# A change to a kernel

A Trainium2 kernel in raw Bass. Each change is traced through the code before it is run; then its result is given, and at the end why.

## The inputs

From the reference program:

~~~python
kernel_name = 'mk_conv_preact_d2_conv_nchw96_7a4a91'
~~~

The reference program's inputs, by name, type and shape:

~~~text
x: float32 [2, 96, 256, 256]
L0_conv_norm1_w: float32 [96]
L0_conv_norm1_b: float32 [96]
L0_conv_wq: float32 [96, 64]
L0_conv_wk: float32 [96, 64]
L0_conv_wv: float32 [96, 96]
L0_conv_wproj: float32 [96, 96]
L0_conv_norm2_w: float32 [96]
L0_conv_norm2_b: float32 [96]
L0_conv_fc1_w: float32 [96, 192]
L0_conv_fc1_b: float32 [192]
L0_conv_dw_w: float32 [192, 1, 5, 5]
L0_conv_dw_b: float32 [192]
L0_conv_fc2_w: float32 [192, 96]
L0_conv_fc2_b: float32 [96]
L1_conv_f_w: float32 [96, 96]
L1_conv_f_b: float32 [96]
L1_conv_v_w: float32 [96, 96]
L1_conv_v_b: float32 [96]
L1_conv_proj_w: float32 [96, 96]
L1_conv_proj_b: float32 [96]
L1_conv_sim_alpha: float32 [1]
L1_conv_sim_beta: float32 [1]
~~~

## The kernel

This version passes the check below. Parts that the changes do not touch are left out, as marked.

~~~python
from contextlib import ExitStack
import numpy as np
import concourse.bass as bass
from concourse import mybir
F32 = mybir.dt.float32
BF16 = mybir.dt.bfloat16
ALU = mybir.AluOpType
ACT = mybir.ActivationFunctionType
AX = mybir.AxisListType
B, C, H, W = 2, 96, 256, 256
PS, STEP = 16, 14
NWIN = 19
LAST = H - PS
HEADS, DQ, DV = 4, 16, 24
TOK = PS * PS
# ... lines 16 to 25 left out
def constants():
# ... lines 27 to 36 left out
    line = np.ones((4, PS), np.float32)
# ... lines 38 to 99 left out
def attention_setup(nc, p, t):
    with ExitStack() as ctx:
# ... lines 102 to 120 left out
        def _(pool):
            pool.memset(t["wproj_heads"][:], 0.0).then_inc(cleared, 1)
# ... lines 123 to 126 left out
        def _(sp):
# ... lines 128 to 135 left out
            for h in range(HEADS):
                sp.dma_start(t["wproj_heads"][32 * h:32 * h + DV, :], p["wproj"][h * DV:(h + 1) * DV, :]).then_inc(loaded, 16)
# ... lines 138 to 207 left out
        psum = ctx.enter_context(nc.psum_tensor("ln_ps", [128, 8, 512], F32))
# ... lines 209 to 255 left out
                    m.then_inc(var_done, 1)
                if stats:
                    pe.wait_ge(x_loaded[u], 8 * (k - u) + 16)
                for c in range(NCK):
                    if stats:
                        if c >= 3:
                            pe.wait_ge(cs_done, BASE + base + (c - 2))
                        pe.matmul(psum[0:C, c % 3, :], t["cen_w"][:, b, :], xin[:, u, c * CK:(c + 1) * CK], start=True, stop=True).then_inc(cen_done, 1)
                        if c >= 1:
                            variance(c - 1)
                    if products:
                        if c == 0:
                            pe.wait_ge(rs_done, BASE + k)
                        pe.wait_ge(z_done, BASE + was + (c - 3))
                        for s in range(CK // 128):
                            m = pe.matmul(psum[0:C, 4 + c % 4, 128 * s:128 * s + 128],
                                          rs[:, 4 * c + s:4 * c + s + 1].to_broadcast([128, C]), t["eye"][:], start=True, stop=True)
                        m.then_inc(bc_done, 1)
                if stats:
                    variance(NCK - 1)
                    pe.wait_ge(cs_done, BASE + base + NCK)
            steps(pe, step)
        @block.scalar
        def _(act):
            def step(u, b, r, k, stats, products):
                if not stats:
                    return
                base = k * NCK
                for c in range(NCK):
                    if c % (NCK // 2) == 0:
                        act.wait_ge(stored[u][c // (NCK // 2)], 8 * (k - u))
                    act.wait_ge(cen_done, BASE + base + (c + 1))
                    act.activation(z[:, u, c * CK:(c + 1) * CK], psum[0:C, c % 3, :], ACT.Identity, bias=t["cen_shift"][:, b:b + 1]).then_inc(cs_done, 1)
                act.wait_ge(var_done, BASE + base + NCK)
                act.activation(sd[:], psum[:, 3, 0:NT], ACT.Sqrt, bias=t["eps5"][:]).then_inc(sd_done, 1)
            steps(act, step)
        @block.vector
        def _(dve):
            def step(u, b, r, k, stats, products):
                base, was = k * NCK, (k - 1) * NCK
                for c in range(NCK):
                    if stats:
                        dve.wait_ge(cs_done, BASE + base + (c + 1))
                        dve.wait_ge(var_done, BASE + base + (c - 1))
                        zc = z[:, u, c * CK:(c + 1) * CK]
                        dve.tensor_tensor(sq[:, c % 2, :], zc, zc, ALU.mult).then_inc(sq_done, 1)
                    if products:
                        dve.wait_ge(bc_done, BASE + was + (c + 1))
                        zc = z[:, 1 - u, c * CK:(c + 1) * CK]
                        dve.tensor_tensor(zc, psum[0:C, 4 + c % 4, :], zc, ALU.mult).then_inc(z_done, 1)
                if stats:
                    dve.wait_ge(sd_done, BASE + k + 1)
                    dve.wait_ge(bc_done, BASE + base)
                    dve.reciprocal(rs[:], sd[:]).then_inc(rs_done, 1)
            steps(dve, step)
def attention(nc, x, yln, x2, vdr, tdr, t, batches=B, bands=NWIN):
    VC = 32
    NB = batches * bands
    NW = NB * NWIN
    YP = 8
    CK = W * PS // YP
    with ExitStack() as ctx:
        def sb(name, shape, dt=F32):
            return ctx.enter_context(nc.sbuf_tensor("at_" + name, shape, dt))
        def sem(name):
            return ctx.enter_context(nc.semaphore("at_" + name))
        rows_in = sb("rows_in", [C, PS * W])
        y = sb("y", [C + 1, 2, W * PS])
        acc = sb("acc", [C, 2, PS * W])
        packed = sb("packed", [128, 2, 2 * CK])
        q = sb("q", [128, 2, W * PS])
        k = sb("k", [128, 2, W * PS])
        qaug = sb("qaug", [128, 2, TOK])
        mz = sb("mz", [128, 2, 2, 128], BF16)
        vaug = sb("vaug", [128, 2, 2, HEADS, VC])
        E = sb("E", [128, 2, HEADS, 2 * TOK])
        turned = sb("turned", [128, 2, TOK])
        rden = sb("rden", [128, 2, 8])
        share = sb("share", [128, 2, 8])
        on = sb("on", [128, 2, TOK])
# ... lines 336 to 342 stand in the diff
        y_loaded, y_turned = sem("y_loaded"), sem("y_turned")
        spread = [sem(f"spread{i}") for i in range(2)]
        qk_done, v_done, s1_done, t_done, s2_done, pv_done, proj_done = (
            sem(s) for s in ("qk_done", "v_done", "s1_done", "t_done", "s2_done", "pv_done", "proj_done"))
        qk_out, v_out, exp_done, pr_out = sem("qk_out"), sem("v_out"), sem("exp_done"), sem("pr_out")
        max_done, qaug_done, turned_done, rden_done, ot_done = (
            sem(s) for s in ("max_done", "qaug_done", "turned_done", "rden_done", "ot_done"))
        share_done, on_done, added, scaled, carried = (sem(s) for s in ("share_done", "on_done", "added", "scaled", "carried"))
        block = ctx.enter_context(nc.Block())
        TRANSFERS = 2 * HEADS
        def at(w):
            return LAST if w == NWIN - 1 else w * STEP
        def where(m):
            return m // NWIN, m % NWIN
        def window(a, s, w):
            return a[:, s, :].rearrange("p (r c) -> p r c", c=W)[:, :, at(w):at(w) + PS]
        def tokens(w, first=0, count=TOK):
            return slice(PS * at(w) + first, PS * at(w) + first + count)
        def kind(w):
            return 0 if w == 0 else 1 if w < NWIN - 2 else 2 if w == NWIN - 2 else 3
        def fresh(n):
            r = n % NWIN
            return range(0, 8) if r == 0 else range(1, 8) if r < NWIN - 1 else range(7, 8)
        def pieces(n):
            return sum(len(fresh(i)) for i in range(n + 1))
        def carries(n):
            return n + 1 - (n // NWIN + 1)
        def rows_of(a, n, first, count):
            b, r = n // NWIN, n % NWIN
            return a[b, :, at(r) + first:at(r) + first + count, :].rearrange("c r w -> c (r w)")
        def chunk_at(n):
            nb, w = where(n)
            return (nb + 1, w - 5) if n < NW and nb + 1 < NB and 5 <= w < 5 + YP else None
        @block.sync
        def _(sp):
            def load_y(n):
                if n:
                    sp.wait_ge(y_turned, YP * n)
                sp.dma_start(rows_in[:], rows_of(yln, n, 0, PS)).then_inc(y_loaded, 16)
            def load_x(n):
                first = 2 * fresh(n)[0]
                sp.dma_start(acc[:, n % 2, first * W:], rows_of(x, n, first, PS - first)).then_inc(x_loaded[n % 2], 16)
            def spread_heads(n, i):
                pair = n * (YP // 2) + i
                sp.wait_ge(qk_out, 2 * pair + 2)
                if i == 0 and n >= 2:
                    sp.wait_ge(s2_done, NWIN * (n - 1))
                cols = slice(2 * CK * i, 2 * CK * (i + 1))
                for z, to in enumerate((q, k)):
                    for h in range(HEADS):
                        sp.dma_start(to[32 * h:32 * h + DQ, n % 2, cols],
                                     packed[64 * z + DQ * h:64 * z + DQ * h + DQ, pair % 2, :]).then_inc(spread[pair % 2], 16)
            PER_BAND = -(-128 // (NB - 2))
            def unroll_taps(first, count):
                for i in range(first, min(first + count, 128)):
                    half, row, e = i // 64, i // 2 % BLK, i % 2
                    start = 2 * (BLK - 1 - row)
                    src = vdr[2 * half + e].rearrange("c a b u e -> (c a b) (u e)")[:, start:start + 2 * BLK]
                    sp.dma_start(tdr[i].rearrange("c (a j) -> (c a) j", j=2 * BLK), src).then_inc(unrolled, 16)
            load_y(0)
            load_x(0)
            load_x(1)
            load_y(1)
            sp.wait_ge(filled, 6)
            for i in range(YP // 2):
                spread_heads(0, i)
            for n in range(NB + 1):
                if n + 1 < NB:
                    spread_heads(n + 1, 0)
                if n >= 1:
                    r = (n - 1) % NWIN
                    sp.wait_ge(added, NWIN * n)
                    rows = STEP if r < NWIN - 2 else 2 if r == NWIN - 2 else PS
                    sp.dma_start(rows_of(x2, n - 1, 0, rows), acc[:, (n - 1) % 2, 0:rows * W]).then_inc(stored, 16)
                if n + 1 < NB:
                    spread_heads(n + 1, 1)
                    spread_heads(n + 1, 2)
                if n >= 1:
                    sp.wait_ge(stored, 16 * n)
                    if n + 1 < NB:
# ... lines 423 to 431 left out
            sp.wait_ge(unrolled, 16 * 128)
        @block.gpsimd
        def _(pool):
            pool.memset(vaug[:], 1.0).then_inc(filled, 1)
            pool.memset(mz[:], 0.0).then_inc(filled, 1)
            pool.memset(q[:], 0.0).then_inc(filled, 1)
            def turn_columns(n, piece):
                if piece == 0:
                    pool.wait_ge(y_loaded, 16 * (n + 1))
                    if n >= 2:
                        pool.wait_ge(v_done, NWIN * (n - 1))
                cols = slice(piece * (W // YP), (piece + 1) * (W // YP))
                pool.tensor_copy(y[0:C, n % 2, :].rearrange("p (c r) -> p c r", r=PS)[:, cols, :],
                                 rows_in[:].rearrange("p (r c) -> p c r", c=W)[:, cols, :]).then_inc(y_turned, 1)
            def scale(n, piece):
                b = n // NWIN
                rows = acc[:, n % 2, piece * 2 * W:(piece + 1) * 2 * W]
                pool.wait_ge(x_loaded[n % 2], 16 * (n // 2 + 1))
                pool.tensor_scalar(rows, rows, t["gn_scale"][:, b:b + 1], t["out_shift"][:, b:b + 1], ALU.mult, ALU.add).then_inc(scaled, 1)
            def normalise(m):
                s = m % 2
                n, w = where(m)
                pool.wait_ge(rden_done, m + 1)
                pool.tensor_tensor(share[:, s, :], rden[:, s, :], t["share"][:, 4 * kind(n % NWIN) + kind(w), :], ALU.mult).then_inc(share_done, 1)
                if m >= 2:
                    pool.wait_ge(ot_done, m - 1)
                pool.wait_ge(share_done, m + 1)
                pool.tensor_tensor(on[:, s, :].rearrange("p (a d) -> p a d", d=VC), turned[:, s, :].rearrange("p (a d) -> p a d", d=VC),
                                   share[:, s, :].unsqueeze(2).to_broadcast([128, 8, VC]), ALU.mult).then_inc(on_done, 1)
            def add(m):
                n, w = where(m)
                pool.wait_ge(pr_out, m + 1)
                if w == 0:
                    pool.wait_ge(scaled, pieces(n))
                    if carries(n):
                        pool.wait_ge(carried, carries(n))
                if m:
                    pool.wait_ge(added, m)
                a = window(acc, n % 2, w)
                pool.tensor_tensor(a, prs[:, m % 2, :].rearrange("p (r c) -> p r c", c=PS), a, ALU.add).then_inc(added, 1)
                if w == NWIN - 1 and n % NWIN < NWIN - 1:
                    first = STEP if n % NWIN < NWIN - 2 else 2
                    pool.wait_ge(added, m + 1)
                    pool.tensor_copy(acc[:, (n + 1) % 2, 0:(PS - first) * W], acc[:, n % 2, first * W:]).then_inc(carried, 1)
            for piece in range(YP):
                turn_columns(0, piece)
            for piece in fresh(0):
                scale(0, piece)
            for n in range(NW + 5):
                if 0 <= n - 3 < NW:
                    normalise(n - 3)
                if n >= 5:
                    add(n - 5)
                nb, w = where(n)
                if nb + 1 < NB:
                    if 2 <= w < 2 + YP:
                        turn_columns(nb + 1, w - 2)
                    if w >= 11 and w - 11 < len(fresh(nb + 1)):
                        scale(nb + 1, fresh(nb + 1)[w - 11])
        @block.scalar
        def _(act):
            def queries_and_keys(n, c):
                i = n * YP + c
                pair = i // 2
                act.wait_ge(qk_done, i + 1)
                if c % 2 == 0 and pair >= 2:
                    act.wait_ge(spread[pair % 2], 16 * TRANSFERS * (pair // 2))
                act.activation(packed[:, pair % 2, CK * (c % 2):CK * (c % 2) + CK], lin_ps, ACT.Copy).then_inc(qk_out, 1)
            def values(m):
                act.wait_ge(v_done, m + 1)
                if m >= 2:
                    act.wait_ge(pv_done, m - 1)
                act.activation(vaug[:, m % 2, :, :, 0:DV].rearrange("p z h d -> p (z h) d"),
                               lin_ps[:, 0:2 * C].rearrange("p (a d) -> p a d", d=DV), ACT.Copy).then_inc(v_out, 1)
            def exponential(m, p):
                act.wait_ge(s2_done, m + 1)
                if m >= 2:
                    act.wait_ge(pv_done, m - 1)
                act.activation(E[:, m % 2, 2 * p:2 * p + 2, :], psum[:, 2 + 2 * p:4 + 2 * p, :], ACT.Exp).then_inc(exp_done, 1)
            def projected(m):
# ... lines 512 to 518 stand in the diff
                queries_and_keys(0, c)
            for n in range(NW + 5):
                if chunk_at(n):
# ... lines 522 to 531 stand in the diff
                if v > 0:
                    pe.wait_ge(v_out, v)
                if i > 0:
                    pe.wait_ge(qk_out, i)
                if m > 0:
                    pe.wait_ge(pr_out, m)
            def queries_and_keys(n, c):
                pe.wait_ge(y_turned, YP * n + c + 1)
                pe.matmul(lin_ps, t["wqk"][:], y[:, n % 2, CK * c:CK * c + CK], start=True, stop=True).then_inc(qk_done, 1)
            def scores_for_max(m, p):
# ... lines 542 to 548 stand in the diff
                else:
                    pe.wait_ge(max_done, 2 * m + 1)
                for j in range(2):
                    for g in range(2):
                        rows = slice(32 * (2 * p + g), 32 * (2 * p + g) + 32)
                        i = pe.matmul(psum[:, g, TOK * j:TOK * j + TOK], q_upper[rows, n % 2, tokens(w, 128 * j, 128)],
                                      k_upper[rows, n % 2, tokens(w)], start=True, stop=True)
                i.then_inc(s1_done, 1)
            def scores(m):
                n, w = where(m)
                pe.wait_ge(qaug_done, m + 1)
                if m:
                    pe.wait_ge(exp_done, 2 * m)
                for j in range(2):
                    for h in range(HEADS):
                        rows = slice(32 * h, 32 * h + 32)
                        i = pe.matmul(psum[:, 2 + h, TOK * j:TOK * j + TOK], k[rows, n % 2, tokens(w, 128 * j, 128)],
                                      qaug[rows, m % 2, :], start=True, stop=True)
                i.then_inc(s2_done, 1)
            def attended(m):
                pe.wait_ge(exp_done, 2 * m + 2)
                pe.wait_ge(v_out, m + 1)
                if m:
                    pe.wait_ge(turned_done, m)
                for z in range(2):
                    for h in range(HEADS):
                        i = pe.matmul(pv_ps[32 * h:32 * h + VC, 0:TOK], vaug[:, m % 2, z, h, :], E[:, m % 2, h, z * TOK:(z + 1) * TOK],
                                      start=(z == 0), stop=(z == 1))
                i.then_inc(pv_done, 1)
            def values(m):
                n, w = where(m)
                for j in range(2):
                    i = pe.matmul(lin_ps[:, j * C:(j + 1) * C], y[0:C, n % 2, tokens(w, 128 * j, 128)], t["wv"][:], start=True, stop=True)
# ... lines 582 to 590 stand in the diff
            pe.wait_ge(filled, 6)
            for c in range(YP):
                lin_free(0, c, 0)
                queries_and_keys(0, c)
            chunks = YP
            for n in range(NW + 5):
                if n < NW:
                    scores_for_max(n, 0)
                if chunk_at(n):
                    lin_free(n - 1, 0, n - 5)
                    queries_and_keys(*chunk_at(n))
# ... lines 602 to 619 stand in the diff
                dve.wait_ge(s1_done, 2 * m + p + 1)
                dve.tensor_reduce(mz[:, m % 2].rearrange("p j (h c) -> p h j c", c=32)[:, 2 * p:2 * p + 2, :, DQ],
                                  psum[:, 0:2, :].rearrange("p h (j n) -> p h j n", n=TOK), AX.X, ALU.max).then_inc(max_done, 1)
            def turn(m):
                dve.wait_ge(pv_done, m + 1)
                if m >= 2:
                    dve.wait_ge(on_done, m - 1)
                dve.transpose(turned[:, m % 2, :], pv_ps[:, 0:TOK]).then_inc(turned_done, 1)
            def denominators(m):
                dve.wait_ge(turned_done, m + 1)
                dve.reciprocal(rden[:, m % 2, :], turned[:, m % 2, :].rearrange("p (a d) -> p a d", d=VC)[:, :, DV]).then_inc(rden_done, 1)
            def turn_back(m):
                dve.wait_ge(on_done, m + 1)
                if m >= 2:
                    dve.wait_ge(proj_done, m - 1)
                dve.transpose(ot[:, m % 2, :], on[:, m % 2, :]).then_inc(ot_done, 1)
            def queries_less_maxima(m):
                n, w = where(m)
                dve.wait_ge(t_done, m + 1)
                if m >= 2:
                    dve.wait_ge(s2_done, m - 1)
                dve.tensor_tensor(qaug[:, m % 2, :], t_ps[:, 0:TOK], q[:, n % 2, tokens(w)], ALU.add).then_inc(qaug_done, 1)
            dve.memset(y[C:C + 1, :, :], 1.0).then_inc(filled, 1)
            for i in range(2):
                dve.tensor_copy(k[:, i, :], t["one_rows"][:].to_broadcast([128, W * PS])).then_inc(filled, 1)
            dve.wait_ge(filled, 6)
            for n in range(NW + 4):
                if n < NW:
                    maxima(n, 0)
                if 0 <= n - 3 < NW:
                    turn(n - 3)
                if n < NW:
# ... lines 652 to 661 stand in the diff
              "eye": ([128, 128], F32), "neg_eye": ([128, 128], BF16), "centre": ([C, C], F32),
              "ones": ([C, 1], F32), "eps5": ([128, 1], F32), "gn_scale": ([C, B], F32), "gn_shift": ([C, B], F32), "cen_shift": ([C, B], F32),
              "out_shift": ([C, B], F32), "cen_w": ([C, B, C], F32)}
    return {k: ctx.enter_context(nc.sbuf_tensor("t_" + k, s, d)) for k, (s, d) in shapes.items()}
CHK = 512
FG = 8
BLK = 32
OWN = 28
NBLK = 9
TAPS = 5
PHASES = 4
COLS = W // PHASES
SHIFTS = 2 * BLK - 1
FIRST = BLK - 1 - TAPS // 2
ROWS2 = 8
UNITS2 = H // ROWS2
def tap_places():
    places = []
    for q in range(PHASES):
        for a in range(2):
            for to in range(PHASES):
                dx = q - to + TAPS // 2 + PHASES * (a - (1 if q >= 2 else 0))
                if 0 <= dx < TAPS:
                    places.append((q, a, to // 2, to % 2, dx))
    return places
def fc1(nc, p, x2, ydr, groups=H // FG):
    NTOK = FG * B * W
    NCK = NTOK // CHK
    NT = NTOK // 128
    with ExitStack() as ctx:
        def sb(name, shape, dt=F32):
            return ctx.enter_context(nc.sbuf_tensor("f1_" + name, shape, dt))
        def sem(name):
            return ctx.enter_context(nc.semaphore("f1_" + name))
        w1 = sb("w1", [C, MLP])
        n2 = sb("n2", [C, 2])
        b1 = sb("b1", [C, 2])
        bias = sb("bias", [C, 2])
        eye = sb("eye", [128, 128])
        centre = sb("centre", [C, C])
        ones = sb("ones", [C, 1])
        eps = sb("eps", [128, 1])
        xin = sb("xin", [C, 2, NTOK])
        z = sb("z", [C, 2, NTOK])
        sq = sb("sq", [C, 2, CHK])
        sd = sb("sd", [128, NT])
        rs = sb("rs", [128, NT])
        yo = sb("yo", [C, 4, 2, 2, 2, B * W // 2])
        psum = ctx.enter_context(nc.psum_tensor("f1_ps", [128, 8, 512], F32))
        w_loaded, filled, w_set, b_done = sem("w_loaded"), sem("filled"), sem("w_set"), sem("b_done")
        x_loaded = [sem(f"x_loaded{i}") for i in range(2)]
        stored = [sem(f"stored{i}") for i in range(4)]
        cen_done, cs_done, sq_done, var_done, sd_done, rs_done, bc_done, z_done, f_done, y_done = (
            sem(s) for s in ("cen_done", "cs_done", "sq_done", "var_done", "sd_done", "rs_done", "bc_done", "z_done", "f_done", "y_done"))
        block = ctx.enter_context(nc.Block())
        def chunk(a, u, c):
            return a[:, u, :].rearrange("c (b r w) -> c b r w", b=B, w=W)[:, :, c, :]
        def steps(eng, step):
            step(0, 0, True, False)
            with eng.Fori(0, (groups - 2) // 2) as j:
                step(1, 2 * j + 1, True, True)
                step(0, 2 * j + 2, True, True)
            step(1, groups - 1, True, True)
            step(0, groups, False, True)
        def load(sp, u, k):
            for b in range(B):
                sp.dma_start(xin[:, u, b * FG * W:(b + 1) * FG * W], x2[b, :, bass.ds(k * FG, FG), :].rearrange("c r w -> c (r w)")).then_inc(x_loaded[u], 16)
        @block.gpsimd
        def _(pool):
            pool.memset(ones[:], 1.0 / C).then_inc(filled, 1)
            pool.memset(eps[:], 1e-5).then_inc(filled, 1)
            with pool.Fori(0, groups) as k:
                for i in range(NCK // 2):
                    pool.wait_ge(y_done, k * NCK + (2 * i + 2))
                    dst = ydr[:, :, bass.ds(k * FG + 2 * i, 2)].rearrange("c f r e k b -> c f (r e k b)")
                    for h in range(2):
                        for f in range(2):
                            pool.dma_start(dst[h * C:(h + 1) * C, f].rearrange("c (r n) -> c r n", r=2), yo[:, i, h, :, f, :]).then_inc(stored[i], 16)
            for i in range(NCK // 2):
                pool.wait_ge(stored[i], 64 * groups)
# ... lines 742 to 859 left out
def conv(nc, p, ydr, sdr, tdr, groups=MLP // 4):
    G, NS, NB, NG = 4, 6, 8, 4
# ... lines 862 to 876 left out
        psum = ctx.enter_context(nc.psum_tensor("cv_ps", [128, NB, 512], F32))
# ... lines 878 to 956 left out
def fc2(nc, p, x, x2, sdr, x1, tab, units=UNITS2):
# ... lines 958 to 960 left out
    with ExitStack() as ctx:
# ... lines 962 to 965 left out
        NB = 2
# ... lines 967 to 971 left out
        psum = ctx.enter_context(nc.psum_tensor("f2_ps", [128, n_ck, 512], F32))
# ... lines 973 to 1092 left out
        psum = ctx.enter_context(nc.psum_tensor("cs_ps", [128, 8, 512], F32))
# ... lines 1094 to 1242 left out
        psum = ctx.enter_context(nc.psum_tensor("cl_ps", [128, 8, 512], F32))
# ... lines 1244 to 1495 left out
~~~

## The check

Each version is built for the chip and then run in the instruction-level simulator with its race detector on. The run must end, and the outputs must be finite and agree with the reference within bounds. A version can fail by a data race, a semaphore race, a deadlock, NaN or inf, wrong values, a read of memory that it has not written, or a refusal by the build. The simulator fills memory that was never written with NaN and refuses most reads of bytes that still belong to an earlier tile.

## Change 1, to the kernel above

~~~diff
--- before.py
+++ after.py
@@ -336,7 +336,8 @@
         ot = sb("ot", [128, 2, TOK])
         prs = sb("prs", [C, 2, TOK])
         psum = ctx.enter_context(nc.psum_tensor("at_ps", [128, 8, 512], F32))
-        t_ps, pv_ps, lin_ps = psum[:, 0, :], psum[:, 6, :], psum[:, 7, :]
+        t_ps, pv_ps, lin_ps = psum[:, 6, TOK:], psum[:, 6, 0:TOK], psum[:, 7, :]
+        proj_ps = psum[0:C, 7, TOK:]
         q_upper, k_upper = (a[:].bitcast(BF16).rearrange("p b (n two) -> p b n two", two=2)[:, :, :, 1] for a in (q, k))
         filled, stored, unrolled = sem("filled"), sem("stored"), sem("unrolled")
         x_loaded = [sem(f"x_loaded{i}") for i in range(2)]
@@ -512,7 +513,7 @@
                 act.wait_ge(proj_done, m + 1)
                 if m >= 2:
                     act.wait_ge(added, m - 1)
-                act.activation(prs[:, m % 2, :].rearrange("p (r c) -> p c r", c=PS), lin_ps[0:C, 0:TOK].rearrange("p (c r) -> p c r", r=PS),
+                act.activation(prs[:, m % 2, :].rearrange("p (r c) -> p c r", c=PS), proj_ps.rearrange("p (c r) -> p c r", r=PS),
                                ACT.Copy).then_inc(pr_out, 1)
             act.wait_ge(filled, 6)
             for c in range(YP):
@@ -522,10 +523,11 @@
                     queries_and_keys(*chunk_at(n))
                 if 0 <= n - 1 < NW:
                     exponential(n - 1, 0)
+                if n >= 5:
+                    projected(n - 5)
+                if 0 <= n - 1 < NW:
                     values(n - 1)
                     exponential(n - 1, 1)
-                if n >= 5:
-                    projected(n - 5)
         @block.tensor
         def _(pe):
             def lin_free(v, i, m):
@@ -542,7 +544,7 @@
                 n, w = where(m)
                 if p == 0:
                     if m:
-                        pe.wait_ge(qaug_done, m)
+                        pe.wait_ge(max_done, 2 * m)
                     if w == 0:
                         for i in range(2):
                             pe.wait_ge(spread[i], 16 * TRANSFERS * (YP // 4) * (n + 1))
@@ -582,9 +584,11 @@
                 i.then_inc(v_done, 1)
             def projection(m):
                 pe.wait_ge(ot_done, m + 1)
-                pe.matmul(lin_ps[0:C, 0:TOK], t["wproj_heads"][:], ot[:, m % 2, :], start=True, stop=True).then_inc(proj_done, 1)
+                pe.matmul(proj_ps, t["wproj_heads"][:], ot[:, m % 2, :], start=True, stop=True).then_inc(proj_done, 1)
             def maxima(m):
                 pe.wait_ge(max_done, 2 * m + 2)
+                if m:
+                    pe.wait_ge(qaug_done, m)
                 for j in range(2):
                     i = pe.matmul(t_ps[:, 128 * j:128 * j + 128], mz[:, m % 2, j, :], t["neg_eye"][:], start=True, stop=True)
                 i.then_inc(t_done, 1)
@@ -602,18 +606,18 @@
                     chunks += 1
                 if 0 <= n - 1 < NW:
                     scores(n - 1)
+                if n >= 5:
+                    lin_free(0, chunks, n - 5)
+                    projection(n - 5)
                 if n < NW:
                     scores_for_max(n, 1)
                 if 0 <= n - 1 < NW:
-                    lin_free(n - 1, chunks, n - 5)
+                    lin_free(n - 1, chunks, 0)
                     values(n - 1)
                 if 0 <= n - 2 < NW:
                     attended(n - 2)
                 if n < NW:
                     maxima(n)
-                if n >= 5:
-                    lin_free(min(n, NW), 0, n - 5)
-                    projection(n - 5)
         @block.vector
         def _(dve):
             def maxima(m, p):
@@ -652,10 +656,10 @@
                     maxima(n, 1)
                 if 0 <= n - 3 < NW:
                     denominators(n - 3)
+                if 0 <= n - 4 < NW:
+                    turn_back(n - 4)
                 if n < NW:
                     queries_less_maxima(n)
-                if 0 <= n - 4 < NW:
-                    turn_back(n - 4)
 def attention_tables(nc, ctx):
     shapes = {"mean_var": ([128, B, 2], F32), "wqk": ([C + 1, 128], F32), "one_rows": ([128, 1], F32), "wv": ([C, C], F32), "wproj": ([C, C], F32),
               "wproj_heads": ([128, C], F32), "share": ([128, 16, 8], F32),
~~~

### Trace

**Step 1. The hunks.**
- `t_ps` moves from bank 0 to bank 6 columns 256:512. `pv_ps` becomes bank 6 columns 0:256. `lin_ps` stays bank 7, and new `proj_ps` is partitions 0:96 of bank 7, columns 256:512.
- ACT `projected` reads `proj_ps`.
- The ACT loop moves `projected(n - 5)` between `exponential(n - 1, 0)` and `values(n - 1)`.
- PE `scores_for_max(m, 0)` waits `max_done` 2m instead of `qaug_done` m.
- PE `projection` writes `proj_ps`, and PE `maxima` gains a `qaug_done` m wait.
- The PE loop moves `projection(n - 5)` before `scores_for_max(n, 1)` with `lin_free(0, chunks, n - 5)`. `values` now uses `lin_free(n - 1, chunks, 0)`.
- The DVE loop puts `turn_back(n - 4)` before `queries_less_maxima(n)`.

**Step 2. Shapes.** TOK = 256, so `t_ps` and `pv_ps` are [128, 256]. The slices `t_ps[:, 128 * j:128 * j + 128]` and `pv_ps[32 * h:32 * h + VC, 0:TOK]` fit. `proj_ps` is [96, 256] and matches `(c r)` with r = 16. All outputs are fp32 within one bank. No SBUF grows. Nothing is illegal here.

**Step 3. Banks 0 and 1 without the `qaug_done` wait.** Could `scores_for_max(n, 0)` overwrite something still being read? The DVE reader of banks 0 and 1 is now only `tensor_reduce`. At n = 1 the wait is `max_done` 2, which both reduces of window 0 satisfy; at n = 100 it is 200. For p = 1, `pe.wait_ge(max_done, 2 * m + 1)` remains. `mz` slot n % 2 was read by PE `maxima(n - 2)`, and DVE has since waited on its `t_done`. The new `max_done` line closes this.

**Step 4. Bank 6, PE against DVE.** Two DVE readers now share it: `turn` and `queries_less_maxima`.
- Trip n = 10: `attended(8)` writes after `turned_done` 8, so `turn(7)` is done, and after `scores(9)` waited `qaug_done` 10, so the read of `t_ps` for window 9 is done.
- `maxima(10)` follows, with `qaug_done` 10 and the same `turned_done`.
- Could `turn(8)`, enabled by `pv_done` 9, read while `maxima(10)` writes? `turn(8)` sits in DVE trip 11, behind `queries_less_maxima(10)`, which waits `t_done` 11. It cannot.
- Trip 2, where `attended(0)` has no `turned_done` wait, is held by `scores(1)` on `qaug_done` 2. In trips NW and NW + 1 there is no `maxima`.

**Step 5. Written bits in bank 6.** The Trainium skill's PSUM page says `first_mm` clears bits over the bank in the written quadrants, not data. `attended` runs z = 0 then z = 1, each head in its own quadrant, and finishes on PE before `maxima` issues. No partial sum is cut, and `pv_ps` data survives until `turn`.

**Step 6. Deadlock.** PE trip 10 waits `ot_done` 6 for `projection(5)`. That is `turn_back(5)`, DVE trip 9, ahead of `queries_less_maxima(9)`, which `scores(9)` already needed. It waits `on_done` 6 from Pool trip 8 and `proj_done` 4 from PE trip 8. ACT trip 10 needs `s2_done` 10, `proj_done` 6, then `v_done` 10, the order in which PE produces them. The last: `projection(NW - 1)` in trip NW + 4 needs `turn_back(NW - 1)` in DVE trip NW + 3, which exists. There is no cycle.

**Step 7. Bank 7, bytes.** `queries_and_keys` writes 512 columns; `lin_free(n - 1, 0, n - 5)` waits for the prior values and projection reads. `projection` waits `qk_out` `chunks` and `pr_out` n - 5, so its own columns are free. `values` writes columns 0:192 after `v_out` n - 1 and `qk_out`. `projected` reads 256:512. No byte is overwritten before its read.

**Step 8. Bank 7, as a bank.** Can PE write one half while ACT reads the other? Trip n = 10:
- PE `projection(5)` increments `proj_done` to 6. ACT, past `exponential(9, 0)`, passes `act.wait_ge(proj_done, m + 1)` and reads bank 7 partitions 0:96.
- PE goes on to `scores_for_max(10, 1)`, which waits `max_done` 21. That is DVE's first reduce of window 10, which depends on `s1_done` 21 and not on this ACT read.
- Next `lin_free(9, 10's chunk count, 0)` waits `v_out` 9 and `qk_out`. The last argument is 0, so `if m > 0: pe.wait_ge(pr_out, m)` emits nothing. `v_out` 9 belongs to trip 9, and this trip's chunk (w = 10 is still within 5 to 12) gives a `qk_out` that ACT issues before `projected(5)`.
- PE `values(9)` then writes bank 7 on all 128 partitions.

Nothing orders `projected(5)` with `values(9)`: the needed `pr_out` 6 is first asked for in trip 11. The columns differ, but the PSUM page measures a PE write and an ACT read in one bank and quadrant as a collision even at disjoint columns. The first occurrence is n = 5, `projected(0)` against `values(4)`.

**Step 9. The other direction.** `projection(n - 5)` no longer waits `v_out`. In trip 10, `scores(9)` waits `exp_done` 18, which includes `exponential(8, 1)`, issued after ACT `values(8)`; that page calls ScalarE strict FIFO, and this trip's chunk also waits `v_out` 9. So the middle is covered. In trip NW + 1 (NW = 722) `scores` and the chunk are absent. PE `projection(718)` waits `pr_out` 718 and `ot_done` 719; ACT `values(721)` comes after `projected(717)`, whose increment gives 718. `v_out` 722 is first waited by `attended(721)`, later in that trip. A second bank 7 overlap is open in the tail.

**Step 10. DVE and Pool.** Moving `turn_back` earlier leaves its `on_done` and `proj_done` waits unchanged; `ot` slot m % 2 was read by `projection(m - 2)`, covered by `proj_done` m - 1. `prs` keeps its `added` m - 1 wait.

**Step 11. Weighing.** Bank 6 is well ordered, values stay right and no cycle appears. Bank 7 is split by columns while the cross-half wait on `pr_out` is gone, so an ACT read and a PE write of the same bank and quadrants are unordered from trip 5 onward, with a tail case later. The forecast is a PSUM bank conflict. The remaining doubt is whether the detector judges by bank or only by bytes.

Verdict before the run: it fails with a data race (chance of passing: 24 in 100).

### Result

The version failed with a data race.

~~~text
PsumBankConflict: PSUM bank conflict (core 0): Activation READ(at_ps) and the earlier PE WRITE(at_ps) both use PSUM bank 7, partitions 0-31, and nothing orders them: the earlier instruction is PE instruction #2451 and engine Activation is only synchronized with PE instructions through #2445.
Prior Instruction I-20690 :  PE Matmult out=[dt.float32@at_ps_set+3680:[[4096, 128], [1, 96]]] in=[dt.float32@t_wv_set:[[96, 96], [1, 96]], dt.float32@at_y_set+1024:[[8192, 96], [1, 128]]] start_tensor_calc=True stop_tensor_calc=True tile_size=(128, 128) tile_position=(0, 0)  update:S[at_v_done]++1
Current Instruction I-11120 : ACT Activation wait:S[at_proj_done]>=1 out=[dt.float32@at_prs_set:[[512, 96], [1, 16], [16, 16]]] in=[dt.float32@at_ps_set+3840:[[4096, 96], [1, 256]], 0, 1, 0] func=ActivationFunctionType.Copy  update:S[at_pr_out]++1
~~~

## Trying a fix

Step 8 found this fault: the bank 7 read at 3840 after `at_proj_done` >= 1 is `projected(0)`; PE #2451, writing at 3680, is `values(4)`. `values` needs `pr_out` n - 4. Step 9's tail opening, `projection` without `v_out`, needs a wait too.

~~~diff
--- before.py
+++ after.py
@@ -608,10 +608,10 @@
                     scores(n - 1)
                 if n >= 5:
-                    lin_free(0, chunks, n - 5)
+                    lin_free(min(n - 1, NW), chunks, n - 5)
                     projection(n - 5)
                 if n < NW:
                     scores_for_max(n, 1)
                 if 0 <= n - 1 < NW:
-                    lin_free(n - 1, chunks, 0)
+                    lin_free(n - 1, chunks, n - 4)
                     values(n - 1)
                 if 0 <= n - 2 < NW:
~~~

`values(n - 1)` now follows `projected(n - 5)`, and every `projection` follows the latest `values` read, tail included. The new risk is a cycle: `projected(n - 5)` needs `proj_done` n - 4, just issued by PE, and `added` n - 6 from Pool trip n - 2; it precedes ACT `values(n - 1)`. The `v_out` n - 1 comes from ACT trip n - 1. Bank 6 is ordered through `qaug_done` and `turned_done`. A pass is likely. Chance of passing: 90 in 100.

The patched version passed the check.

The run confirms that the message's conflict is gone and that the added waits end without a deadlock; the patched version was not run on a chip. The patch cures the fault: both bank 7 orders are real, the layout and loop order stay. It gives up overlap of `projected` with `values`. The tail wait was not tested alone.

## Why change 1 failed

The deciding rule is in the Trainium skill's PSUM page: two engines on one bank and quadrant must be ordered, even at disjoint columns. Before the change `projection` stood last in its trip behind `lin_free(min(n, NW), 0, n - 5)`, and the next trip's waits asked for its read before `values`.

That page measured TensorE writes against ScalarE reads raising the error and spoiling the read, so on a chip the same error and wrong data are to be expected if the two overlap in time (not run).

The trace in hindsight. The forecast was right, and steps 8 and 9 hold. Step 8 decided it, down to the first pair.

The doubt in step 11, whether the detector judges by bank or only by bytes, is settled: by bank.

Step 9's second fault recounts correctly: at n = 723, `projection(718)` waits for `pr_out` 718 but not `v_out` 722, while ACT may still read for `values(721)`. The message does not reach it, and no run showed it. The patched version does not have it: `lin_free(min(n - 1, NW), chunks, n - 5)` gives `v_out` 722 there.

The count NW = 722 in step 9 takes the printed defaults `batches=B, bands=NWIN`; the call of `attention` is among the left-out lines.

To carry over. When a change lets two uses share a PSUM bank or drops a wait between them, check each access, read or write, against every access by another engine to the same bank and quadrant, whatever the columns, in the first trip and in the tail where other waits vanish.
